# A change to a kernel

A Trainium2 kernel in Tile. Each change is traced through the code before it is run; then its result is given, and at the end why.

## The reference

~~~python
import numpy as np
import jax
import jax.numpy as jnp
def _softmax(x, axis=-1):
    return jax.nn.softmax(x, axis=axis)
def _gelu(x):
    return jax.nn.gelu(x, approximate=True)
def _silu(x):
    return jax.nn.silu(x)
def _sigmoid(x):
    return jax.nn.sigmoid(x)
def _layernorm(x, axis=-1, eps=1e-5):
    m = jnp.mean(x, axis=axis, keepdims=True)
    v = jnp.var(x, axis=axis, keepdims=True)
    return (x - m) / jnp.sqrt(v + eps)
def _scatter_add(tgt, idx, src, axis=0):
    return tgt.at[idx].add(src)
def _segment_sum(src, seg, n):
    return jax.ops.segment_sum(src, seg, n)
kernel_name = 'mk_adj_seq_d2_adj_512_3ed22e'
def setup_inputs(seed: int = 0):
    np.random.seed(seed)
    _w = jnp.asarray
    def _rec_inputs():
        import jax
        import jax.numpy as jnp
        _gk = jax.random.key(seed)
        x = 7.22e-05 + 1 * jax.random.normal(jax.random.fold_in(_gk, 1), (64, 256, 512), jnp.float32)
        _a = jax.random.bernoulli(jax.random.fold_in(_gk, 2), 0.03125, (64, 256, 256))
        _a = jnp.logical_or(_a, jnp.swapaxes(_a, -1, -2))
        _a = jnp.logical_or(_a, jnp.eye(256, dtype=bool))
        _af = _a.astype(jnp.float32)
        adj = _af
        return x, adj
    x, adj = _rec_inputs()
    def _L0_gnn_setup():
        import jax, jax.numpy as jnp
        import numpy as np
        BS, N, H = (8, 2048, 512)
        NEG_INF = -1000000000.0
        LEAKY_SLOPE = 0.01
        key = jax.random.key(seed)
        ks = jax.random.split(key, 8)
        feats = jax.random.normal(ks[0], (BS, N, H), dtype=jnp.float32)
        adj = jax.random.randint(ks[1], (BS, N, N), 0, 2).astype(jnp.float32)
        adj = jnp.maximum(adj, jnp.eye(N, dtype=jnp.float32)[None])
        s = 1.0 / np.sqrt(H)
        return {'feats': feats, 'adj_mat': adj, 'fc_w': jax.random.normal(ks[2], (H, H), dtype=jnp.float32) * s, 'fc_b': jax.random.normal(ks[3], (H,), dtype=jnp.float32) * s, 'q_w': jax.random.normal(ks[4], (1, H), dtype=jnp.float32) * s, 'q_b': jax.random.normal(ks[5], (1,), dtype=jnp.float32) * s, 'k_w': jax.random.normal(ks[6], (1, H), dtype=jnp.float32) * s, 'k_b': jax.random.normal(ks[7], (1,), dtype=jnp.float32) * s}
    _L0_gnn_all = _L0_gnn_setup()
    _L0_gnn_in = {k: v for k, v in _L0_gnn_all.items() if k in ('fc_w', 'fc_b', 'q_w', 'q_b', 'k_w', 'k_b', )}
    del _L0_gnn_all
    def _L1_gnn_setup():
        import jax, jax.numpy as jnp
        import numpy as np
        NUM_HEADS = 8
        EPS = 1e-09
        key = jax.random.key(seed)
        ks = jax.random.split(key, 8)
        B, N, D = (2, 2048, 512)
        s = 1.0 / np.sqrt(D)
        x = jax.random.normal(ks[0], (B, N, D), dtype=jnp.float32)
        adjacency = jax.random.uniform(ks[1], (B, N, N), dtype=jnp.float32)
        W_q = jax.random.normal(ks[2], (D, D), dtype=jnp.float32) * s
        W_k = jax.random.normal(ks[3], (D, D), dtype=jnp.float32) * s
        W_v = jax.random.normal(ks[4], (D, D), dtype=jnp.float32) * s
        b_q = jnp.zeros((D,), jnp.float32)
        b_k = jnp.zeros((D,), jnp.float32)
        b_v = jnp.zeros((D,), jnp.float32)
        w_g = jax.random.normal(ks[5], (2 * D,), dtype=jnp.float32) * (1.0 / np.sqrt(2 * D))
        b_g = jnp.zeros((), jnp.float32)
        return {'x': x, 'adjacency': adjacency, 'W_q': W_q, 'b_q': b_q, 'W_k': W_k, 'b_k': b_k, 'W_v': W_v, 'b_v': b_v, 'w_g': w_g, 'b_g': b_g}
    _L1_gnn_all = _L1_gnn_setup()
    _L1_gnn_in = {k: v for k, v in _L1_gnn_all.items() if k in ('W_q', 'b_q', 'W_k', 'b_k', 'W_v', 'b_v', 'w_g', 'b_g', )}
    del _L1_gnn_all
    return {
        "x": x,
        "adj": adj,
        "L0_gnn_fc_w": _L0_gnn_in["fc_w"],
        "L0_gnn_fc_b": _L0_gnn_in["fc_b"],
        "L0_gnn_q_w": _L0_gnn_in["q_w"],
        "L0_gnn_q_b": _L0_gnn_in["q_b"],
        "L0_gnn_k_w": _L0_gnn_in["k_w"],
        "L0_gnn_k_b": _L0_gnn_in["k_b"],
        "L1_gnn_W_q": _L1_gnn_in["W_q"],
        "L1_gnn_b_q": _L1_gnn_in["b_q"],
        "L1_gnn_W_k": _L1_gnn_in["W_k"],
        "L1_gnn_b_k": _L1_gnn_in["b_k"],
        "L1_gnn_W_v": _L1_gnn_in["W_v"],
        "L1_gnn_b_v": _L1_gnn_in["b_v"],
        "L1_gnn_w_g": _L1_gnn_in["w_g"],
        "L1_gnn_b_g": _L1_gnn_in["b_g"],
    }
def reference(x, adj, L0_gnn_fc_w, L0_gnn_fc_b, L0_gnn_q_w, L0_gnn_q_b, L0_gnn_k_w, L0_gnn_k_b, L1_gnn_W_q, L1_gnn_b_q, L1_gnn_W_k, L1_gnn_b_k, L1_gnn_W_v, L1_gnn_b_v, L1_gnn_w_g, L1_gnn_b_g):
    import jax
    import jax.numpy as jnp
    def _L0_gnn_ref(feats, adj_mat, fc_w, fc_b, q_w, q_b, k_w, k_b):
        import jax, jax.numpy as jnp
        import numpy as np
        BS, N, H = (8, 2048, 512)
        NEG_INF = -1000000000.0
        LEAKY_SLOPE = 0.01
        feat_proj = jnp.einsum('bnh,oh->bno', feats, fc_w) + fc_b
        q = jnp.einsum('bnh,oh->bno', feat_proj, q_w) + q_b
        k = jnp.einsum('bnh,oh->bno', feat_proj, k_w) + k_b
        logits = q + jnp.swapaxes(k, 2, 1)
        masked = logits + (1.0 - adj_mat) * NEG_INF
        masked = jnp.where(masked >= 0, masked, LEAKY_SLOPE * masked)
        atten = jax.nn.softmax(masked, axis=-1)
        out = jnp.einsum('bnm,bmh->bnh', atten, feat_proj)
        return out + feats
    def _L1_gnn_ref(x, adjacency, W_q, b_q, W_k, b_k, W_v, b_v, w_g, b_g):
        import jax, jax.numpy as jnp
        import numpy as np
        NUM_HEADS = 8
        EPS = 1e-09
        B, N, D = x.shape
        H = NUM_HEADS
        hd = D // H
        Q = (x @ W_q + b_q).reshape(B, N, H, hd)
        K = (x @ W_k + b_k).reshape(B, N, H, hd)
        V = (x @ W_v + b_v).reshape(B, N, H, hd)
        scores = jnp.einsum('bihd,bjhd->bhij', Q, K) / jnp.sqrt(jnp.float32(hd))
        a = x @ w_g[:D]
        c = x @ w_g[D:]
        soul_bias = a[:, :, None] + c[:, None, :] + b_g
        scores = scores + (soul_bias + jnp.log(adjacency + EPS))[:, None, :, :]
        attn = jax.nn.softmax(scores, axis=-1)
        out = jnp.einsum('bhij,bjhd->bihd', attn, V).reshape(B, N, D)
        return out + x
    x = _L0_gnn_ref(x, adj, L0_gnn_fc_w, L0_gnn_fc_b, L0_gnn_q_w, L0_gnn_q_b, L0_gnn_k_w, L0_gnn_k_b)
    x = _L1_gnn_ref(x, adj, L1_gnn_W_q, L1_gnn_b_q, L1_gnn_W_k, L1_gnn_b_k, L1_gnn_W_v, L1_gnn_b_v, L1_gnn_w_g, L1_gnn_b_g)
    return x
~~~

## The kernel

This version passes the check below. Parts that the changes do not touch are left out, as marked.

~~~python
from contextlib import ExitStack
import concourse.bass as bass
import concourse.tile as tile
from concourse import act_sets
from concourse import mybir
from concourse.bass import ts
from concourse.masks import make_identity
from concourse._compat import with_exitstack
F32 = mybir.dt.float32
I32 = mybir.dt.int32
AF = mybir.ActivationFunctionType
ALU = mybir.AluOpType
AX = mybir.AxisListType
ENGINES = {getattr(mybir.EngineType, e) for e in ("PE", "DVE", "Activation", "Pool", "SP")}
P = 128
# ... lines 16 to 38 left out
):
    nc = tc.nc
    NB, N, D = x.shape
    NH = 8
    HD = D // NH
    B = 32
    RS = P // 4
    NC = D // P
    TPG = N // P
    GP = 2
    T = GP * TPG
    TOK = GP * N
    NG = NB // GP
    SCALE = 1.0 / HD**0.5
    HALF = D // 2
# ... lines 54 to 56 left out
    const = ctx.enter_context(tc.tile_pool(name="const", bufs=1))
    both = [i for i, a in enumerate(act_sets.SETS) if a.name == "natural_log_exp_and_others"]
# ... lines 59 to 69 left out
    def column(src, tag, pool=const, q=nc.sync):
# ... lines 71 to 73 left out
    def row(src, tag, pool=const):
# ... lines 75 to 85 left out
            pt = psum.tile([P, 512], F32, tag="bank", name=f"pfc_{hc}")
# ... lines 87 to 94 left out
    recip0 = const.tile([P, NG, T], F32, tag="recip0", name="recip0")
    recip1 = const.tile([P, NR, GP, NC, N // B], F32, tag="recip1", name="recip1")
    def fast():
        main = ExitStack()
        with main:
            one = main.enter_context(tc.tile_pool(name="one", bufs=1))
            wts = main.enter_context(tc.tile_pool(name="wts", bufs=1))
            two = main.enter_context(tc.tile_pool(name="two", bufs=2))
            four = main.enter_context(tc.tile_pool(name="four", bufs=4))
            eight = main.enter_context(tc.tile_pool(name="eight", bufs=8))
            ps = main.enter_context(
                tc.tile_pool(name="ps", bufs=8, space=bass.MemoryType.PSUM)
            )
            def bank(name):
                return ps.tile([P, 512], F32, tag="bank", name=name)
            dram = main.enter_context(
                tc.tile_pool(name="dram", bufs=2, space=bass.MemoryType.DRAM)
            )
            drams = main.enter_context(
                tc.tile_pool(name="drams", bufs=4, space=bass.MemoryType.DRAM)
            )
            def load_adj(g):
                a_sb = one.tile([P, TPG, GP * N // B, B], F32, tag="adj", name=f"adj_{g}")
                src = af[ts(g, TOK), :].rearrange(
# ... lines 119 to 123 left out
            def load_x(g):
# ... lines 125 to 136 left out
            fc_nat = one.tile([P, T, D], F32, tag="xT", name="fc_nat")
# ... lines 138 to 181 left out
            def constant():
                both = two.tile([P, NC], F32, tag="c", name="qk_col")
# ... lines 184 to 187 left out
                pk = bank("pk")
# ... lines 189 to 195 left out
            def constants_of_projections():
                pc = bank("pc")[:, 0:HALF]
                for c in range(NC):
                    for n, (w, o) in enumerate(((wq_sb, 0), (wq_sb, 1), (wv_sb, 0), (wv_sb, 1))):
                        nc.tensor.matmul(
# ... lines 201 to 203 left out
                            skip_group_check=True,
                        )
                rows = two.tile([P, HALF], F32, tag="xt", name="pc_rows")
                nc.scalar.copy(rows, pc)
                def add():
                    pt = bank("pct")
                    for m in range(2):
                        nc.tensor.transpose(pt[:, ts(m, P)], rows[:, ts(m, P)], ident)
                    cols = pt[:, 0 : 2 * P].rearrange("p (m n r) -> p n m r", m=2, r=RS)
                    for n, col in enumerate((bq_col, bq_col, bv_col, bv_col)):
                        half = col[:, ts(n % 2, 2)]
                        nc.vector.tensor_tensor(half, half, cols[:, n, :, 0], ALU.add)
                    nc.vector.tensor_tensor(bv_col, bv_col, fcb_col, ALU.add)
# ... lines 217 to 229 left out
            def blocks_of_tokens(xT, name):
                b11, b12, b21, b22 = (block(xT, f, k) for f, k in ((0, 0), (0, 1), (1, 0), (1, 1)))
                s = one.tile([P, 4, 2, N], F32, tag="tb", name=name)
                sums = ((b12, b11), (b22, s[:, 0]), (b22, b12), (b21, s[:, 1]))
                def issue(n):
                    nc.vector.tensor_tensor(s[:, n], *sums[n], ALU.subtract)
                return {1: b11, 2: b21, 3: b22, 4: s[:, 3], 5: s[:, 0], 6: s[:, 1], 7: s[:, 2]}, issue
            def blocks_of_x1(xp, name):
# ... lines 238 to 244 left out
                s = one.tile([P, 4, TPG * HALF], F32, tag="tb", name=name)
# ... lines 246 to 248 left out
                xc = one.tile([P, 3, TPG * HALF], F32, tag="xT", name=f"{name}_c")
                def issue(n):
                    nc.vector.tensor_tensor(t[n], *sums[n], ALU.subtract)
                def copy(n):
                    nc.scalar.copy(place(xc[:, n]), (given[0], given[2], given[3])[n])
# ... lines 254 to 259 left out
                return blocks, copies, issue, copy
            class Product:
                def __init__(self, name, a, b, out, rows, bias=None):
                    self.name, self.a, self.b, self.out = name, a, b, out
                    self.rows, self.bias = rows, bias
                def add(self, n, dst, start):
                    a, b = a_w[self.a][n], self.b[n]
                    l, r = (b, a) if self.rows else (a, b)
                    for m in range(2):
                        for k in range(2):
                            o, lk, rk = dst[:, m], l[:, k], r[:, k]
                            if len(rk.shape) == 3:
                                o = o.rearrange("p (t n) -> p t n", t=TPG)
                            elif len(rk.shape) == 4:
                                o = o.rearrange("p (t a m) -> p t a m", t=TPG, m=B)
                            nc.tensor.matmul(
                                o, lhsT=lk[:, ts(m, P)] if len(lk.shape) == 2 else lk[:, m], rhs=rk,
                                start=(start and m == 0 and k == 0), stop=(m == 1 and k == 1),
                                skip_group_check=True,
                            )
                def fresh(self, n):
                    dst = bank(f"{self.name}_{n}").rearrange("p (m k) -> p m k", m=2)
                    self.add(n, dst, True)
                    return dst
                def read(self, dst, src, o):
                    if self.bias is None:
                        nc.scalar.copy(dst, src)
                        return
                    for m in range(2):
                        nc.scalar.activation(
                            dst[:, m], src[:, m], AF.Identity,
                            bias=self.bias[:, 2 * o + m : 2 * o + m + 1],
                        )
                def keep(self, src, o, n):
                    s = four.tile([P, 2, HALF], F32, tag="s", name=f"{self.name}_s{n}")
                    self.read(s, src, o)
                    return s
                def sum(self, o, k, src, s):
                    nc.vector.tensor_tensor(self.out(o, k), src, s, ALU.add)
                def p1(self):
                    self.r = self.fresh(1)
                def keep_1(self):
                    self.s1 = self.keep(self.r, 0, 1)
                def p2(self):
                    self.r1 = self.fresh(2)
                def sum_00(self):
                    self.sum(0, 0, self.r1, self.s1)
                def p6(self):
                    self.add(6, self.r, False)
                    self.s2 = self.keep(self.r, 1, 2)
                def p7(self):
                    self.r2 = self.fresh(7)
                def p5(self):
                    self.add(5, self.r, False)
                    self.s4 = self.keep(self.r, 1, 4)
                def sum_11(self):
                    self.sum(1, 1, self.r2, self.s4)
                def p3(self):
                    self.add(3, self.r, False)
                    self.read(self.out(0, 1), self.r, 0)
                def p4(self):
                    self.add(4, self.r2, False)
                def sum_10(self):
                    self.sum(1, 0, self.r2, self.s2)
            class Mixed(Product):
                def __init__(self, name, a, b, out, r):
                    super().__init__(name, a, b, out, True)
                    self.recip = r
                def keep(self, src, o, n):
                    k = n // 4
                    s = four.tile([P, 2, HALF], F32, tag="s", name=f"{self.name}_s{n}")
                    for m in range(2):
                        nc.scalar.mul(s[:, m], src[:, m], self.recip[:, TPG * k + m : TPG * k + m + 1])
                    nc.gpsimd.tensor_tensor(s, s, self.out(o, k), ALU.add)
                    return s
                def sum(self, o, k, src, s):
                    dst = self.out(o, k)
                    for m in range(2):
                        nc.vector.scalar_tensor_tensor(
                            dst[:, m], src[:, m], self.recip[:, TPG * k + m : TPG * k + m + 1],
                            s[:, m], ALU.mult, ALU.add,
                        )
                def p3(self):
                    self.r3 = self.fresh(3)
                def add_01(self):
# ... lines 345 to 350 stand in the diff
                    out=junk, in0=src, in1=w_row, scale=1.0, scalar=init,
                    op0=ALU.mult, op1=ALU.add, accum_out=dst,
                )
            v_all = one.tile([P, T, D], F32, tag="v", name="v")
            q_cols = const.tile([P, B], F32, tag="q_cols", name="q_cols")
            nc.gpsimd.memset(q_cols, 0.0)
            ALL = 2 * NC * N // B + TOK // B
            class Group:
                older = None
                def __init__(self, g):
                    self.g = g
                    self.k = two.tile([P, T], F32, tag="k", name=f"k_{g}")
                    self.q = q_cols
                def load_adj(self):
                    self.a = load_adj(self.g)
                def load_x(self):
                    self.x = load_x(self.g)
                def dot_k(self, t):
                    dot_rows(
                        self.x[:, t, :], wk_row, kqc if self.g == 0 else 0.0,
                        self.k[:, t : t + 1], f"jk_{self.g}_{t}",
                    )
                def dot_q(self, t):
                    dot_rows(
                        self.x[:, t, :], wq_row, 0.0, self.q[:, t : t + 1], f"jq_{self.g}_{t}"
                    )
                def adjt(self, mask=False):
                    g = self.g
                    self.am = two.tile([P, TPG, GP, N], F32, tag="am", name=f"am_{g}")
                    self.e0 = one.tile([P, TPG, GP, N], F32, tag="e0", name=f"e0_{g}")
                    flat = "p j g i -> p (j g i)"
                    am, e0 = self.am.rearrange(flat), self.e0.rearrange(flat)
                    nc.vector.transpose(am, self.a.rearrange("p j b c -> p (j b c)"))
                    if mask:
                        nc.vector.tensor_scalar(e0, am, 1.0, 1e9, ALU.subtract, ALU.mult)
                def mask(self):
                    flat = "p j g i -> p (j g i)"
                    am, e0 = self.am.rearrange(flat), self.e0.rearrange(flat)
                    nc.scalar.activation(e0, am, AF.Identity, bias=minus)
                    nc.scalar.activation(e0, e0, AF.Identity, bias=kqc, scale=1e9)
                def add_eps(self):
                    am = self.am.rearrange("p j g i -> p (j g i)")
                    nc.scalar.activation(am, am, AF.Identity, bias=eps)
                def queries(self):
                    pt = bank(f"qrow_{self.g}")
# ... lines 396 to 400 left out
                    self.qrow = one.tile([P, TOK], F32, tag="qrow", name=f"qrow_{self.g}")
                    nc.scalar.copy(self.qrow, pt)
                def turn_q(self):
                    self.qt = two.tile([P, B], F32, tag="qt", name=f"qt_{self.g}")
                    nc.vector.transpose(self.qt, self.q)
                def spread(self):
                    q = dram.tile([B, P // B, B], F32, tag="q", name=f"q_{self.g}")
                    nc.sync.dma_start(q.rearrange("t a r -> a t r"), self.qt)
                    self.qrow = one.tile([P, TOK], F32, tag="qrow", name=f"qrow_{self.g}")
                    nc.sync.dma_start(
                        self.qrow,
                        q[0:T].rearrange("t a r -> (t a r)").unsqueeze(0).to_broadcast([P, TOK]),
                    )
                def weights(self, jc):
                    for gr in range(GP):
                        self.logits(jc, gr)
                    self.leaky(jc)
                def logits(self, jc, gr):
                    t = gr * TPG + jc
                    eg = self.e0[:, jc, gr]
                    nc.vector.scalar_tensor_tensor(
                        eg, self.qrow[:, ts(gr, N)], self.k[:, t : t + 1], eg, ALU.add, ALU.add
                    )
                def leaky(self, jc):
# ... lines 425 to 434 stand in the diff
                        self.parts_all = two.tile(
                            [P, ALL], F32, tag="part", name=f"part0_{self.g}"
                        )
                    else:
                        self.parts_all = self.older.part_all
                    nc.vector.transpose(self.es0t, self.es0)
                def part_0(self):
                    nc.vector.tensor_reduce(
                        self.parts_all[:, ALL - TOK // B : ALL],
                        self.es0t.rearrange("p (m c) -> p m c", c=B), AX.X, ALU.add,
                    )
                def recip(self):
                    lo = ALL - TOK // B
                    first = lo if self.older is None else 0
                    all_sums = bank(f"rc_{self.g}")[:, 0:ALL]
                    nc.tensor.matmul(
                        all_sums[:, first:ALL], lhsT=every, rhs=self.parts_all[:, first:ALL],
                        start=True, stop=True,
                    )
# ... lines 454 to 456 left out
                    tot = one.tile([P, T], F32, tag="tot0", name=f"tot0_{self.g}")
                    for q in range(P // B):
                        rows = slice(q * B, (q + 1) * B)
                        nc.scalar.copy(
                            tot[rows, :], pt[rows, :].rearrange("p (t q) -> p q t", q=P // B)[:, q]
                        )
                    nc.vector.reciprocal(recip0[:, self.g, :], tot)
                def sums(self):
                    sm = bank(f"sm0_{self.g}")[:, 0:P]
                    for jc in range(TPG):
                        for t in range(T):
                            gr, ic = divmod(t, TPG)
                            nc.tensor.matmul(
                                sm[ts(t, RS), :], lhsT=ones[:, 0, :], rhs=self.e0[:, jc, gr, ts(ic, P)],
                                start=(jc == 0), stop=(jc == TPG - 1), tile_position=(0, t * RS),
                            )
                    self.sms = one.tile([P, P], F32, tag="oTs", name=f"sms_{self.g}")
                    nc.scalar.copy(self.sms, sm)
                def recip_of_sums(self):
                    pt = bank(f"rc_{self.g}")[:, 0:P]
                    nc.tensor.transpose(pt, self.sms, ident)
# ... lines 478 to 505 stand in the diff
                    fp = v_all
                    for t in range(T):
                        pt = bank(f"xTp_{g}_{t}")
                        for c in range(NC):
                            nc.tensor.transpose(pt[:, ts(c, P)], self.x[:, t, ts(c, P)], ident)
                        nc.vector.tensor_copy(
                            xT[:, :, ts(t, P)], pt.rearrange("p (c n) -> p c n", c=NC)
                        )
                        if t == 0:
                            spread_rows(rows_qk)
                    fcT = transposed_weights(fc_nat, wts, ps, nc.scalar.copy)
                    for t in range(T):
                        self.dot_q(t)
                    def product(t):
                        pp = bank(f"fp_{g}_{t}")
                        for c in range(NC):
                            nc.tensor.matmul(
                                pp, lhsT=xT[:, c, ts(t, P)], rhs=fcT[:, c, :],
                                start=(c == 0), stop=(c == NC - 1),
                            )
                        nc.scalar.copy(fp[:, t, :], pp)
# ... lines 527 to 529 left out
                    for t in range(T):
                        self.dot_k(t)
                    self.adjt(True)
# ... lines 533 to 535 left out
                    self.add_eps()
# ... lines 537 to 546 left out
                    self.begin()
                    sums = blocks_of_weights(wv_sb, "v") + blocks_of_weights(fcT, "fc")
                    for t in range(T):
                        gr, ic = divmod(t, TPG)
                        po = bank(f"x1p_{g}_{t}")
                        for j in range(TPG):
                            nc.tensor.matmul(
                                po, lhsT=self.e0[:, j, gr, ts(ic, P)], rhs=fp[:, gr * TPG + j, :],
# ... lines 555 to 558 left out
                        nc.vector.scalar_tensor_tensor(
                            self.x[:, t, :], po, recip0[:, g, t : t + 1], self.x[:, t, :],
                            ALU.mult, ALU.add,
# ... lines 562 to 565 left out
                def begin(self):
                    g = self.g
                    def to(dst):
                        return lambda o, k: block(dst, o, k)
                    def to_v(o, k):
                        return self.v[:, TPG * k : TPG * (k + 1), o * HALF : (o + 1) * HALF]
                    self.d = {}
                    self.e, self.esum, self.oTs, self.sms1, self.osb = {}, {}, {}, {}, {}
                    self.x1T = one.tile([P, 2, GP, TPG * HALF], F32, tag="x1T", name=f"x1T_{g}")
                    self.c = two.tile([P, T], F32, tag="c", name=f"c_{g}")
                    self.qT = one.tile([P, NC, TOK], F32, tag="qT", name=f"qT_{g}")
                    self.kT = one.tile([P, NC, TOK], F32, tag="kT", name=f"kT_{g}")
                    self.v = v_all
                    b, c, self.xsum, self.copy = blocks_of_x1(self.x1T, f"t1b_{g}")
                    self.pv = Product(f"pv_{g}", "v", c, to_v, True)
                    self.pq = Product(f"pq_{g}", "q", b, to(self.qT), False, bq_col)
                    self.pk = Product(f"pk_{g}", "k", b, to(self.kT), False)
                def turn_x(self, o, k):
                    x1 = self.x[:, TPG * k : TPG * (k + 1), o * HALF : (o + 1) * HALF]
                    xt = two.tile([P, TPG * HALF], F32, tag="xt", name=f"xt_{self.g}_{o}{k}")
                    nc.vector.transpose(
                        xt.rearrange("p (q n m) -> p n q m", q=P // B, m=B), x1
                    )
                    self.xt = xt
                def put(self, o, k):
                    d = drams.tile([P, TPG * HALF], F32, tag="x1", name=f"xd_{self.g}_{o}{k}")
                    nc.sync.dma_start(d, self.xt)
                    self.d[o, k] = d
                def fetch(self, o, k):
                    src = self.d[o, k].rearrange("(a r) (q n) -> q r a n", r=B, q=P // B)
                    dst = self.x1T[:, o, k].rearrange("(q r) (a n) -> q r a n", r=B, a=P // B)
# ... lines 597 to 610 left out
                def keys(self, t):
# ... lines 612 to 614 left out
                def residual(self, gr):
# ... lines 616 to 626 left out
                def turn_residual(self, gr):
# ... lines 628 to 632 left out
                def scores(self, u):
# ... lines 634 to 656 left out
                def factor(self, u, jc):
# ... lines 658 to 662 left out
                def both(self, u):
                    self.esum[u] = one.tile([P, 2, 2, N], F32, tag="es", name=f"es_{self.g}_{u}")
                    nc.vector.tensor_tensor(self.esum[u], self.e[u, 0], self.e[u, 1], ALU.add)
                def attend(self, gr):
                    g = self.g
                    tag = "adj" if g == NG - 1 and gr == 0 else "oTs"
                    self.oTs[gr] = one.tile([P, 2, 512], F32, tag=tag, name=f"oTs_{g}_{gr}")
# ... lines 670 to 684 left out
                def est(self, u):
# ... lines 686 to 692 left out
                def part_of(self, u):
# ... lines 694 to 697 left out
                def totals_0(self):
                    half = NC * N // B // 2
# ... lines 700 to 706 left out
                def ratios_0(self):
# ... lines 708 to 716 left out
                def ratios(self, gr):
# ... lines 718 to 724 left out
                def sums_of_e(self, gr):
                    g = self.g
                    sm = bank(f"sm_{g}_{gr}")[:, 0:N]
                    for hg in range(2):
                        for jc in range(TPG):
                            for n in range(4):
                                nc.tensor.matmul(
# ... lines 732 to 734 left out
                                    tile_position=(0, n * RS), skip_group_check=True,
                                )
                    self.sms1[gr] = two.tile([P, N], F32, tag="xt", name=f"sms1_{g}_{gr}")
                    nc.scalar.copy(self.sms1[gr], sm)
                def turn(self, gr):
                    g = self.g
                    self.osb[gr] = one.tile([P, NC * N], F32, tag="osb", name=f"osb_{g}_{gr}")
                    nc.vector.transpose(self.osb[gr], self.oTs[gr].rearrange("p a i -> p (a i)"))
                def ratios_r(self, gr):
                    g, nb = self.g, N // B
                    rc = two.tile([P, 2, nb], F32, tag="rc", name=f"rc_{g}_{gr}")
# ... lines 746 to 754 left out
                def divide(self, gr):
# ... lines 756 to 763 left out
                def complete(self, gr):
                    nc.vector.tensor_tensor(self.xb[gr], self.osb[gr], self.xb[gr], ALU.add)
                    self.osb[gr] = self.xb[gr]
                def ratios_t(self, gr):
                    self.st = one.tile([P, N], F32, tag="es", name=f"st_{self.g}_{gr}")
                    nc.vector.transpose(self.st, self.sms1[gr])
                def finish(self, gr, hg):
                    g, nb = self.g, N // B
                    if hg == 0:
                        self.osb[gr] = one.tile(
                            [P, NC * N], F32, tag=("e0", "osb")[gr], name=f"osb_{g}_{gr}"
# ... lines 775 to 778 left out
                    nc.vector.transpose(o, self.oTs[gr][:, hg, :])
# ... lines 780 to 782 left out
                    nc.vector.tensor_tensor(o, o, self.xb[gr][:, ts(hg, 512)], ALU.add)
                    if hg == 1:
                        self.store(gr, gr == 0)
                def store(self, gr, last=False):
                    queues = 2 * (nc.sync, nc.scalar) if last else 4 * (nc.sync,)
                    dst = of[ts(self.g * GP + gr, N), :].rearrange(
                        "(b r) (n q c) -> q r n b c", r=B, q=P // B, c=B
                    )
                    src = self.osb[gr].rearrange("p (n b c) -> p n b c", n=NC, c=B)
                    for q in range(P // B):
                        queues[q].dma_start(dst[q], src[q * B : (q + 1) * B])
            def in_range(lo, hi, name):
                n0, n1 = (hi - lo) * T, (hi - lo) * GP * NC * N // B
                ok = one.tile([P, n0 + n1], F32, tag="junk", name=f"ok_{name}")
                for src, a, b in ((recip0[:, lo:hi].rearrange("p g t -> p (g t)"), 0, n0),
                                  (recip1[:, (lo + 1) % NR : (lo + 1) % NR + hi - lo].rearrange(
                                      "p g a h b -> p (g a h b)"), n0, n0 + n1)):
                    nc.vector.tensor_scalar(ok[:, a:b], src, R_LOW, None, ALU.is_ge)
                    nc.vector.scalar_tensor_tensor(
                        ok[:, a:b], src, R_HIGH, ok[:, a:b], ALU.is_le, ALU.mult
                    )
                okp = const.tile([P, 1], F32, tag=f"okp_{name}", name=f"okp_{name}")
                nc.vector.tensor_reduce(okp, ok, AX.X, ALU.min)
                if "all" in checked:
                    nc.vector.tensor_tensor(okp, okp, checked["all"], ALU.min)
                checked["all"] = okp
            FIRST = """
                F.features_first
                F.pq.p1 F.pq.keep_1 F.copy:0 F.pk.p1 F.pk.keep_1 F.pv.p1 F.pv.keep_1 F.keys:2 F.keys:3
                F.xsum:0 F.keys:0 F.xsum:1 F.keys:1 X.load_x X.load_adj F.xsum:2 F.pq.p6
                F.pq.p7 F.pq.p2 F.pq.sum_00 F.xsum:3 X.dot_q:0 X.dot_q:1
                F.pq.p5 F.pk.p6 F.pq.sum_11 F.pq.p3 X.dot_q:2 X.dot_q:3 X.turn_q X.spread
                F.pq.p4 F.pq.sum_10 F.copy:1 F.copy:2 X.adjt X.dot_k:0 X.dot_k:1
                F.pk.p7 F.pk.p5 F.pk.sum_11 F.residual:0 X.dot_k:2 F.pk.p2 F.pk.sum_00 X.dot_k:3
                F.turn_residual:0 F.pk.p3 F.pk.p4 F.pk.sum_10 X.mask X.add_eps
                F.pv.p6 F.pv.p7 X.logits:0:0 X.logits:0:1 X.logits:1:0 X.leaky:0 X.logits:1:1
# ... lines 819 to 845 stand in the diff
                A.part_of:3 F.pv.p6 F.scores:2 F.scores:3 F.scores:0 F.scores:1 F.pv.p7
                A.totals:1 F.pv.p5 F.pv.p3 F.residual:1 F.factor:2:0 F.factor:2:1
                F.factor:3:0 F.factor:3:1 F.factor:0:0 F.factor:0:1 F.factor:1:0 F.pv.sum_11
                A.ratios:1 F.factor:1:1 A.divide:1 A.complete:1 A.store:1 F.turn_residual:1
                F.sums_of_e:1 F.sums_of_e:0 F.attend:1 F.ratios_t:1 F.ratios_r:1
                F.ratios_t:0 F.ratios_r:0 F.pv.p2 check_ranges F.pv.sum_00 F.pv.p4
                turn_checked F.finish:1:0 F.pv.sum_10 F.finish:1:1 F.attend:0 flag_ready
                F.finish:0:0 F.finish:0:1
            """
            def check_ranges():
                in_range(NG - NCHECK, NG, "last")
            def turn_checked():
                checked["row"] = bank("pok")[0:1, 0:P]
                nc.tensor.transpose(checked["row"], checked["all"], ident)
            def flag_ready():
                oks = one.tile([1, 2], F32, tag="oks", name="oks")
                nc.vector.tensor_reduce(oks[:, 0:1], checked["row"], AX.X, ALU.min)
                nc.vector.tensor_copy(flag, oks[:, 0:1])
            checked = {}
            def step(d, a, f, n, own):
                f.older = d
                groups = {"D": d, "A": a, "F": f, "X": n}
                pieces = (FIRST if a is None else STEP).split()
                if n is None:
                    pieces = pieces[: pieces.index("F.pk.p4") + 1] + LAST.split()
# ... lines 871 to 882 left out
            with tc.manual_schedule(engines=ENGINES):
                f = Group(0)
                f.x, f.a = x_0, adj_0
                warm = bank("warm")
# ... lines 887 to 892 left out
                for g in range(NG):
                    n = Group(g + 1) if g + 1 < NG else None
                    def check():
                        if d is not None and d.g % NCHECK == 1:
                            in_range(max(d.g + 1 - NCHECK, 0), d.g + 1, f"{d.g}")
                    own = {
                        "check": check, "check_ranges": check_ranges, "turn_checked": turn_checked,
# ... lines 900 to 903 left out
    def general(pool):
        w = dict(
            fcb_row=row(fc_b, "fcb_row", pool), bv_row=row(b_v, "bv_row", pool),
            wga_row=row(w_g[0:D], "wga_row", pool), wgc_row=row(w_g[D : 2 * D], "gwgc_row", pool),
# ... lines 908 to 914 left out
        with tc.tile_pool(name="gwps", bufs=2, space=bass.MemoryType.PSUM) as wps:
            fcT = transposed_weights(fc_nat, pool, wps, nc.vector.tensor_copy)
        with tc.For_i(0, NG, 1) as g, ExitStack() as stack:
            one = stack.enter_context(tc.tile_pool(name="gone", bufs=1))
            ps = stack.enter_context(
                tc.tile_pool(name="gps", bufs=4, space=bass.MemoryType.PSUM)
            )
            def bank(name):
                return ps.tile([P, 512], F32, tag="gbank", name=name)
            def tile_of(shape, name):
                return one.tile([P, *shape], F32, tag=name, name=name)
            tok = bass.ds(g * TOK, TOK)
            x_sb = tile_of([T, D], "gx")
# ... lines 928 to 930 left out
            def transposed(src, name):
                dst = tile_of([NC, TOK], name)
                for c in range(NC):
                    pt = bank(f"{name}p{c}")
                    for t in range(T):
                        nc.tensor.transpose(pt[:, ts(t, P)], src[:, t, ts(c, P)], ident)
                    nc.vector.tensor_copy(dst[:, c, :], pt)
                return dst
            def product(dst, lhsT, rhs):
                for c in range(NC):
                    nc.tensor.matmul(
                        dst, lhsT=lhsT(c), rhs=rhs(c), start=(c == 0), stop=(c == NC - 1)
                    )
            def dots(src, w_row, init, name):
                dst = tile_of([T], name)
# ... lines 946 to 952 left out
            def as_row(col, name):
# ... lines 954 to 958 left out
                dst = tile_of([TOK], name)
# ... lines 960 to 965 left out
            xT = transposed(x_sb, "gxT")
# ... lines 967 to 970 left out
            e0 = tile_of([T, N], "ge0")
# ... lines 972 to 974 left out
            for t in range(T):
                pf = bank(f"gpf{t}")
# ... lines 977 to 1031 left out
            for t in range(T):
                j0 = (t // TPG) * TPG
                for h in range(NH):
# ... lines 1035 to 1042 left out
                    s1 = tile_of([1], "gs1")
# ... lines 1044 to 1065 left out
    with tc.If(fine == 0):
        with tc.tile_pool(name="gw", bufs=1) as pool:
# ... lines 1068 to 1097 left out
~~~

## The check

Each version is built for the chip and then run in the instruction-level simulator with its race detector on. The run must end, and the outputs must be finite and agree with the reference within bounds. A version can fail by a data race, a semaphore race, a deadlock, NaN or inf, wrong values, a read of memory that it has not written, or a refusal by the build. The simulator fills memory that was never written with NaN and refuses most reads of bytes that still belong to an earlier tile. Tile gives a tile its slot at its first write; tiles of one tag take their slots in the order in which the code first writes them, while other ready work may be reordered; a deadlock over slots is found when the kernel is built.

## Change 1, to the kernel above

~~~diff
--- before.py
+++ after.py
@@ -345,6 +345,51 @@
                     self.sum(0, 1, self.r, self.out(0, 1))
                 def sum_01(self):
                     self.sum(0, 1, self.r3, self.out(0, 1))
+            class Mix:
+                def __init__(self, name, a, b, out):
+                    self.name, self.a, self.b, self.out = name, a, b, out
+                def add(self, n, dst, start):
+                    for g in range(GP):
+                        for m in range(2):
+                            nc.tensor.matmul(
+                                dst[:, g, m], lhsT=self.a[n][:, g, ts(m, P)], rhs=self.b[n][:, g],
+                                start=(start and g == 0 and m == 0), stop=(g == GP - 1 and m == 1),
+                                skip_group_check=True,
+                            )
+                def fresh(self, n):
+                    dst = bank(f"{self.name}_{n}").rearrange("p (g m k) -> p g m k", g=GP, m=2)
+                    self.add(n, dst, True)
+                    return dst
+                def keep(self, src, n):
+                    s = four.tile([P, GP, 2, N // 2], F32, tag="s", name=f"{self.name}_s{n}")
+                    nc.scalar.copy(s, src)
+                    return s
+                def sum(self, o, k, src, s):
+                    nc.vector.tensor_tensor(self.out(o, k), src, s, ALU.add)
+                def p1(self):
+                    self.r = self.fresh(1)
+                    self.s1 = self.keep(self.r, 1)
+                def p7(self):
+                    self.r2 = self.fresh(7)
+                    self.s7 = self.keep(self.r2, 7)
+                def p6(self):
+                    self.add(6, self.r, False)
+                    self.s2 = self.keep(self.r, 2)
+                def p2(self):
+                    self.r1 = self.fresh(2)
+                def sum_00(self):
+                    self.sum(0, 0, self.r1, self.s1)
+                def p5(self):
+                    self.add(5, self.r, False)
+                def sum_11(self):
+                    self.sum(1, 1, self.r, self.s7)
+                def p4(self):
+                    self.add(4, self.r2, False)
+                def sum_10(self):
+                    self.sum(1, 0, self.r2, self.s2)
+                def p3(self):
+                    self.add(3, self.r, False)
+                    nc.scalar.copy(self.out(0, 1), self.r)
             def dot_rows(src, w_row, init, dst, name):
                 junk = one.tile([P, D], F32, tag="junk", name=name)
                 nc.vector.tensor_tensor_reduce(
@@ -425,10 +470,6 @@
                     e = self.e0[:, jc].rearrange("p g i -> p (g i)")
                     nc.vector.scalar_tensor_tensor(e, e, 0.01, e, ALU.mult, ALU.max)
                     nc.scalar.activation(e, e, AF.Exp)
-                def add_tiles(self):
-                    self.es0 = two.tile([P, TOK], F32, tag="xt", name=f"es0_{self.g}")
-                    e0, es0 = self.e0, self.es0.rearrange("p (g i) -> p g i", g=GP)
-                    nc.vector.tensor_tensor(es0, e0[:, 0], e0[:, 1], ALU.add)
                 def turn_0(self):
                     self.es0t = two.tile([P, TOK], F32, tag="xt", name=f"es0t_{self.g}")
                     if self.older is None:
@@ -478,28 +519,54 @@
                     nc.vector.reciprocal(
                         recip0[:, self.g, :], pt.rearrange("p (t r) -> p t r", t=T)[:, :, 0]
                     )
-                def mix(self, c):
+                def begin_mix(self):
+                    g, half = self.g, N // 2
+                    self.yT = one.tile([P, NC, TOK], F32, tag="xT", name=f"yT_{g}")
+                    self.xs = one.tile([P, 4, GP, HALF], F32, tag="tb", name=f"xs_{g}")
+                    self.et = one.tile([P, 3, GP, half], F32, tag="oTs", name=f"et_{g}")
+                    self.es0 = two.tile([P, TOK], F32, tag="xt", name=f"es0_{g}")
+                    x = self.x.rearrange("p (g j) (f d) -> p f j g d", j=TPG, f=2)
+                    self.xb11, self.xb12, self.xb21, self.xb22 = (
+                        x[:, f, j] for f, j in ((0, 0), (0, 1), (1, 0), (1, 1))
+                    )
+                    self.eb11, self.eb12, self.eb21, self.eb22 = (
+                        self.e0[:, j, :, ts(i, half)] for j, i in ((0, 0), (0, 1), (1, 0), (1, 1))
+                    )
+                    es0 = self.es0.rearrange("p (g i n) -> p i g n", g=GP, n=half)
+                    xs, et = self.xs, self.et
+                    self.sums_x = (
+                        (xs[:, 0], self.xb21, self.xb22, ALU.subtract),
+                        (xs[:, 1], self.xb11, xs[:, 0], ALU.subtract),
+                        (xs[:, 2], self.xb21, self.xb11, ALU.subtract),
+                        (xs[:, 3], self.xb12, xs[:, 1], ALU.subtract),
+                    )
+                    self.sums_e = (
+                        (et[:, 0], self.eb12, self.eb11, ALU.subtract),
+                        (et[:, 1], self.eb22, et[:, 0], ALU.add),
+                        (et[:, 2], self.eb21, et[:, 1], ALU.subtract),
+                        (es0[:, 0], self.eb11, self.eb21, ALU.add),
+                        (es0[:, 1], self.eb12, self.eb22, ALU.add),
+                    )
+                    a = {1: self.xb11, 2: self.xb12, 3: xs[:, 3], 4: self.xb22, 5: xs[:, 0],
+                         6: xs[:, 1], 7: xs[:, 2]}
+                    b = {1: self.eb11, 2: self.eb21, 3: self.eb22, 4: et[:, 2], 5: et[:, 0],
+                         6: et[:, 1], 7: es0[:, 1]}
+                    yT = self.yT.rearrange("p (f m) (g k n) -> p f k g m n", f=2, g=GP, n=half)
+                    self.y = Mix(f"y_{g}", a, b, lambda o, k: yT[:, o, k])
+                def sum_x(self, n):
+                    dst, l, r, op = self.sums_x[n]
+                    nc.gpsimd.tensor_tensor(dst, l, r, op)
+                def sum_e(self, n):
+                    dst, l, r, op = self.sums_e[n]
+                    nc.vector.tensor_tensor(dst, l, r, op)
+                def begin_features(self):
                     g = self.g
-                    if c == 0:
-                        def of_tokens(src):
-                            return lambda o, k: src[
-                                :, TPG * k : TPG * (k + 1), o * HALF : (o + 1) * HALF
-                            ]
-                        self.yT = one.tile([P, NC, TOK], F32, tag="xT", name=f"yT_{g}")
-                        b, self.ysum = blocks_of_tokens(self.yT, f"tb_{g}")
-                        self.pf = Mixed(
-                            f"pf_{g}", "fc", b, of_tokens(self.x), recip0[:, g, :]
-                        )
-                    y = bank(f"y_{g}_{c}")
-                    for gr in range(GP):
-                        for j in range(TPG):
-                            nc.tensor.matmul(
-                                y[:, ts(gr, N)], lhsT=self.x[:, gr * TPG + j, ts(c, P)],
-                                rhs=self.e0[:, j, gr, :],
-                                start=(gr == 0 and j == 0), stop=(gr == GP - 1 and j == TPG - 1),
-                                skip_group_check=True,
-                            )
-                    nc.scalar.copy(self.yT[:, c, :], y)
+                    def of_tokens(src):
+                        return lambda o, k: src[
+                            :, TPG * k : TPG * (k + 1), o * HALF : (o + 1) * HALF
+                        ]
+                    b, self.ysum = blocks_of_tokens(self.yT, f"tb_{g}")
+                    self.pf = Mixed(f"pf_{g}", "fc", b, of_tokens(self.x), recip0[:, g, :])
                 def features_first(self):
                     g = self.g
                     xT = one.tile([P, NC, TOK], F32, tag="qT", name=f"xT_{g}")
@@ -819,27 +886,7 @@
                 F.pv.p5 F.pv.p2 F.pv.sum_11 X.leaky:1 F.pv.p3 F.pv.p4 F.pv.sum_00 F.pv.sum_10
             """
             STEP = """
-                F.begin F.add_tiles F.turn_0 A.scores:0 A.factor:0:0 A.factor:0:1 F.part_0
-                A.both:0 A.scores:1 A.factor:1:1 A.scores:2 A.scores:3 F.mix:0 A.factor:1:0
-                A.factor:2:0 F.mix:1 A.factor:2:1 A.factor:3:1 F.recip F.ysum:0 F.mix:2
-                F.mix:3 A.factor:3:0 D.ratios:1 F.ysum:1 D.divide:1 A.est:0 F.pf.p1 F.ysum:2
-                A.both:1 F.pf.p2 F.pf.keep_1 F.pf.sum_00 F.turn_x:0:0 F.ysum:3 F.put:0:0
-                F.pf.p6 F.pf.p7 A.part_of:0 A.residual:1 F.pf.p5 F.pf.add_01 F.pf.p3
-                F.fetch:0:0 F.pf.sum_01 F.pf.sum_11 F.turn_x:1:1 F.put:1:1 F.turn_x:0:1
-                A.attend:0 A.est:1 D.complete:1 A.part_of:1 A.turn:0 F.put:0:1 A.attend:1
-                F.copy:0 F.fetch:0:1 A.totals_0 A.ratios_0 F.pf.p4 F.fetch:1:1 F.pf.sum_10
-                F.pq.p1 F.turn_x:1:0 F.put:1:0 F.fetch:1:0 A.both:2 F.xsum:0 F.pq.keep_1
-                F.keys:2 F.pk.p1 F.pk.keep_1 F.xsum:1 F.xsum:2 F.keys:3 A.est:2 D.store:1
-                F.keys:0 A.divide:0 F.pv.p1 F.keys:1 F.pv.keep_1 F.pq.p6 F.pq.p7 F.pq.p2
-                A.complete:0 X.load_x F.pq.sum_00 A.part_of:2 F.pq.p5 F.pq.sum_11 F.pk.p6
-                F.copy:2 F.xsum:3 A.turn_residual:1 F.pq.p3 F.pq.p4 A.both:3 X.load_adj
-                X.dot_q:0 X.dot_q:1 F.pq.sum_10 X.dot_q:2 F.copy:1 X.dot_q:3 X.turn_q
-                A.turn:1 X.dot_k:0 F.pk.p7 F.pk.p5 F.pk.sum_11 X.dot_k:1 X.adjt F.pk.p2
-                X.mask F.pk.p3 F.pk.p4 X.spread X.dot_k:2 X.dot_k:3 check F.pv.p6 A.est:3
-                F.pk.sum_00 F.pv.p7 X.logits:1:1 F.pv.p5 F.residual:0 F.pv.p2 F.pk.sum_10
-                A.part_of:3 X.add_eps X.logits:0:0 X.logits:0:1 F.pv.sum_11 F.pv.p3
-                X.leaky:0 X.logits:1:0 X.leaky:1 F.pv.sum_00 A.store:0 F.turn_residual:0
-                F.pv.p4 F.pv.sum_10
+                F.begin_mix F.sum_x:0 F.sum_e:3 F.sum_e:4 F.sum_e:0 F.turn_0 F.sum_x:1 F.sum_e:1 F.part_0 F.sum_x:2 F.sum_e:2 F.sum_x:3 A.scores:0 A.factor:0:0 A.factor:0:1 A.both:0 A.scores:1 A.factor:1:1 A.scores:2 A.scores:3 F.y.p1 F.y.p7 F.y.p6 F.y.p2 F.y.sum_00 F.y.p5 F.y.sum_11 F.y.p4 F.y.sum_10 F.recip D.ratios:1 D.divide:1 F.y.p3 F.begin_features F.pf.p2 F.pf.p1 F.pf.keep_1 F.ysum:2 F.ysum:0 F.ysum:1 F.pf.p7 F.pf.sum_00 F.begin F.turn_x:0:0 F.put:0:0 F.pf.p6 F.ysum:3 F.pf.p3 F.pf.p5 F.pf.add_01 F.pf.sum_11 F.turn_x:1:1 F.fetch:0:0 F.put:1:1 F.pf.sum_01 F.turn_x:0:1 A.factor:1:0 A.factor:2:0 A.factor:2:1 A.factor:3:1 A.factor:3:0 A.est:0 A.both:1 A.part_of:0 A.residual:1 A.attend:0 A.est:1 D.complete:1 A.part_of:1 A.turn:0 F.put:0:1 A.attend:1 F.copy:0 F.fetch:0:1 A.totals_0 A.ratios_0 F.pf.p4 F.fetch:1:1 F.pf.sum_10 F.pq.p1 F.turn_x:1:0 F.put:1:0 F.fetch:1:0 A.both:2 F.xsum:0 F.pq.keep_1 F.keys:2 F.pk.p1 F.pk.keep_1 F.xsum:1 F.xsum:2 F.keys:3 A.est:2 D.store:1 F.keys:0 A.divide:0 F.pv.p1 F.keys:1 F.pv.keep_1 F.pq.p6 F.pq.p7 F.pq.p2 A.complete:0 X.load_x F.pq.sum_00 A.part_of:2 F.pq.p5 F.pq.sum_11 F.pk.p6 F.copy:2 F.xsum:3 A.turn_residual:1 F.pq.p3 F.pq.p4 A.both:3 X.load_adj X.dot_q:0 X.dot_q:1 F.pq.sum_10 X.dot_q:2 F.copy:1 X.dot_q:3 X.turn_q A.turn:1 X.dot_k:0 F.pk.p7 F.pk.p5 F.pk.sum_11 X.dot_k:1 X.adjt F.pk.p2 X.mask F.pk.p3 F.pk.p4 X.spread X.dot_k:2 X.dot_k:3 check F.pv.p6 A.est:3 F.pk.sum_00 F.pv.p7 X.logits:1:1 F.pv.p5 F.residual:0 F.pv.p2 F.pk.sum_10 A.part_of:3 X.add_eps X.logits:0:0 X.logits:0:1 F.pv.sum_11 F.pv.p3 X.leaky:0 X.logits:1:0 X.leaky:1 F.pv.sum_00 A.store:0 F.turn_residual:0 F.pv.p4 F.pv.sum_10
             """
             LAST = """
                 F.pk.sum_00 F.pk.sum_10 F.residual:0 A.store:0 F.turn_residual:0 A.est:3
~~~

### Trace

1. The diff, in order.
 - New class `Mix`: seven-product block multiply; three `bank` tiles, three tiles of tag "s".
 - `add_tiles` removed; its `es0` moves to `begin_mix`.
 - `mix` removed. `begin_mix` makes `yT` (tag "xT"), `xs` ("tb"), `et` ("oTs"), `es0` ("xt") and block views; `sum_x` (GpSimd) and `sum_e` (Vector) are added; `begin_features` takes over `pf`.
 - `STEP` is rewritten: the y products come before the `pf` products, `F.begin` comes after `F.pf.sum_00`, and five `A.factor` pieces come later.

2. Algebra. Let a = x blocks (feature half, token half) and b = e0 blocks (token half, query half). `sums_x` gives S0 = a21−a22, S1 = a11−a21+a22, S2 = a21−a11, S3 = a12−a11+a21−a22. `sums_e` gives E0 = b12−b11, E1 = b22+b12−b11, E2 = b21−E1, and the column sums b11+b21 and b12+b22. The tables pair S0·E0 (5), S1·E1 (6), S2·(b12+b22) (7), S3·b22 (3), a22·E2 (4).
 - P1+P6 = a11b22+a11b12−a21b22−a21b12+a21b11+a22b22+a22b12−a22b11.
 - Adding P5 gives U = a11b22+a11b12−a21b22+a22b22. U+P7 = a21b12+a22b22, the right block 22. U+P3 = a11b12+a12b22, the right block 12.
 - P1+P6+P7+P4 = a21b11+a22b21, the right block 21. P1+P2 is block 11.

3. Does the code collect those sums at the right moments? Order: `p1 p7 p6 p2 sum_00 p5 sum_11 p4 sum_10 ... p3`. `s1` is copied from `r` before `p6` adds. `s7` is copied from `r2` before `p4` adds. `s2` is P1+P6, copied before `p5`. `sum_11` reads `self.r` = U plus `s7`, before `p3` adds. `sum_10` reads `r2` = P7+P4 plus `s2`. All four agree with step 2.

4. Shapes. x is [128, T=4, 512]; `"p (g j) (f d) -> p f j g d"` sends t = 2g+j to (g, j), the same index as the old `gr * TPG + j`. A block is [128, 2, 256], and `[:, g, ts(m, P)]` is [128,128]. `e0[:, j, :, ts(i, 128)]` is [128, 2, 128], so each rhs has 128 columns. `dst[:, g, m]` is columns (2g+m)·128 onward: four runs fill 512 fp32, one 2 KiB bank. Output view `"p (f m) (g k n) -> p f k g m n"`: feature chunk 2f+m, token 256g+128k+n, which is where the old `y[:, ts(gr, N)]` copy put it. Each Vector operand has at most three free dimensions.

5. PSUM bits: do the four regions of a bank disturb one another? `start` holds only for g=0, m=0 of a fresh product. The Trainium skill's PSUM page says the first flagged matmul clears the whole bank's bits and an unflagged one overwrites where clear and adds where set. So (0,1), (1,0), (1,1) overwrite on the fresh pass, and the later `add(..., False)` accumulates in all four. Nothing flagged touches that bank again before release.

6. Operand rules. `sum_x` uses only SBUF on GpSimd, as that engine needs. `sum` has one PSUM input and one SBUF input. `scalar.copy` from PSUM to fp32 SBUF is legal. Every view begins at partition 0, so no quadrant mismatch arises.

7. Does any tag deadlock?
 - "tb" (one slot): the previous group's `t1b` is last read by the previous step's products; `xs` is first written by `F.sum_x:0` and last read by `F.y.p3`; `tb_g` is first written by `F.ysum:2`, after it; `t1b_g` by `F.xsum:0`, after `F.pf.p4`. Both sizes are 2048 floats.
 - "oTs" (one slot): the old owner is read by `F.turn_residual:0` of the previous step. `et` is last read by `F.y.p4`; the next writer is `A.attend:0`, later. 768 floats fit in 1024.
 - "xT": `yT` is first written by `F.y.sum_00`. Its next owner, `xc`, is written by `F.copy:0`; the only later feature product, `F.pf.p4`, takes `s[:, 3]`, in "tb", so `yT` is free by then.
 - "xt" (two slots): `es0` stays until `F.y.p7`, `es0t` until `F.part_0`; the next printed writer is `F.turn_x:0:0`, far later.
 - "s" (four slots): y holds at most three, all read by `sum_10`, before `pf.keep_1`.

8. Banks. y has r, r2 and r1 open, 3 of 8. `F.recip` adds its own with only y's `r` left. `pf` has at most r1, r, r2, r3, and `sum_00` frees r1 before `F.pf.p3`. At `A.attend:0` only `r2` remains, as in the old list. The lines of `scores` and `factor` are left out; whether the delayed factors hold PSUM is not printed. `both` adds `self.e[u, 0]` and `self.e[u, 1]` into a 1024-float tile, two banks' worth per operand, so eight such operands could not all sit in eight banks; that points to SBUF.

9. Is `F.begin` now too late? It creates `self.d`, `x1T`, `qT`, `pq`, `pk`, `pv`. The first users are `F.put:0:0` (`self.d`), `F.fetch:0:0` and `F.copy:0`, all after it. `turn_x` itself needs only `self.x`. `features_first` still calls `begin` for group 0, which never runs `begin_mix`.

10. The reordered `pf` pieces. `p2` and `p1` read `yT`; by then `F.y.sum_00/11/10` and `p3` have written all four blocks. `ysum:2`, then 0, then 1: entry 1 needs `s[:, 0]`, written. `p7` needs s2, `p6` s1, `p5` s0, `p4` s3 by `ysum:3`: each earlier. `keep_1` needs `recip0`, written in `F.recip`. `add_01` reads `r` after `p5`; `p3` fills its own `r3`, so moving it ahead of `p5` changes nothing. x is overwritten first by `sum_00`, after every y product has read it.

11. `put` takes the latest `self.xt`: 0:0, then 1:1, then 0:1 each reach `put` before another `turn_x`. `A.est:0` precedes `A.both:1`, which reuses the one "es" slot. `A.factor:1:0` precedes `A.both:1`; all factors precede `A.attend:0` and `X.adjt`.

12. Are all sums of e0 still formed? `es0[:, 0]` and `es0[:, 1]` are written by `sum_e:3` and `sum_e:4`, both ahead of `F.turn_0`, together equal to the old add over both token halves. The cut `pieces.index("F.pk.p4")` still finds its word, and every old piece except `F.add_tiles` and the `F.mix` pieces occurs in the new list.

13. Rounding: could differing exp scales lose small columns? The logits are sums of two terms of about unit spread, and leaky keeps negative ones near exp(0). Weights lie roughly between 1 and a few thousand, so fp32 cancellation costs about 1e-3 in an unnormalised sum at worst, less after division.

14. Weighing. No fault follows from the printed lines. The riskiest new access is `et` in the single "oTs" slot; it closes because `F.y.p4` precedes `A.attend:0`. The residual risk lies in unprinted `factor`, `est` and `step` lines and in the tolerance. The forecast is a pass.

Verdict before the run: it passes the check (chance of passing: 87 in 100).

### Result

The version passed the check.

## Why change 1 passed

A near version produced NaN or inf:

~~~text
NonfiniteError: dt.float32@sc_1_2_0_1_1184_set:[[512, 128], [1, 512]]_acted has 1 nonfinite elements, 0.00152587890625%
~~~

From that version to this one:

~~~diff
--- before.py
+++ after.py
@@ -887,5 +887,5 @@
             """
             STEP = """
-                F.begin_mix F.sum_x:0 F.sum_e:3 F.sum_e:4 F.sum_e:0 F.turn_0 F.sum_x:1 F.sum_e:1 F.part_0 F.sum_x:2 F.sum_e:2 F.sum_x:3 A.scores:0 A.factor:0:0 A.factor:0:1 A.both:0 A.scores:1 A.factor:1:1 A.scores:2 A.scores:3 F.y.p1 F.y.p7 F.y.p6 F.y.p2 F.y.sum_00 F.y.p5 F.y.sum_11 F.y.p4 F.y.sum_10 F.recip D.ratios:1 D.divide:1 F.y.p3 F.begin_features F.pf.p2 F.pf.p1 F.pf.keep_1 F.ysum:2 F.ysum:0 F.ysum:1 F.pf.p7 F.pf.sum_00 F.begin F.turn_x:0:0 F.put:0:0 F.pf.p6 F.ysum:3 F.pf.p3 F.pf.add_01 F.pf.p5 F.pf.sum_11 F.turn_x:1:1 F.fetch:0:0 F.put:1:1 F.pf.sum_01 F.turn_x:0:1 A.factor:1:0 A.factor:2:0 A.factor:2:1 A.factor:3:1 A.factor:3:0 A.est:0 A.both:1 A.part_of:0 A.residual:1 A.attend:0 A.est:1 D.complete:1 A.part_of:1 A.turn:0 F.put:0:1 A.attend:1 F.copy:0 F.fetch:0:1 A.totals_0 A.ratios_0 F.pf.p4 F.fetch:1:1 F.pf.sum_10 F.pq.p1 F.turn_x:1:0 F.put:1:0 F.fetch:1:0 A.both:2 F.xsum:0 F.pq.keep_1 F.keys:2 F.pk.p1 F.pk.keep_1 F.xsum:1 F.xsum:2 F.keys:3 A.est:2 D.store:1 F.keys:0 A.divide:0 F.pv.p1 F.keys:1 F.pv.keep_1 F.pq.p6 F.pq.p7 F.pq.p2 A.complete:0 X.load_x F.pq.sum_00 A.part_of:2 F.pq.p5 F.pq.sum_11 F.pk.p6 F.copy:2 F.xsum:3 A.turn_residual:1 F.pq.p3 F.pq.p4 A.both:3 X.load_adj X.dot_q:0 X.dot_q:1 F.pq.sum_10 X.dot_q:2 F.copy:1 X.dot_q:3 X.turn_q A.turn:1 X.dot_k:0 F.pk.p7 F.pk.p5 F.pk.sum_11 X.dot_k:1 X.adjt F.pk.p2 X.mask F.pk.p3 F.pk.p4 X.spread X.dot_k:2 X.dot_k:3 check F.pv.p6 A.est:3 F.pk.sum_00 F.pv.p7 X.logits:1:1 F.pv.p5 F.residual:0 F.pv.p2 F.pk.sum_10 A.part_of:3 X.add_eps X.logits:0:0 X.logits:0:1 F.pv.sum_11 F.pv.p3 X.leaky:0 X.logits:1:0 X.leaky:1 F.pv.sum_00 A.store:0 F.turn_residual:0 F.pv.p4 F.pv.sum_10
+                F.begin_mix F.sum_x:0 F.sum_e:3 F.sum_e:4 F.sum_e:0 F.turn_0 F.sum_x:1 F.sum_e:1 F.part_0 F.sum_x:2 F.sum_e:2 F.sum_x:3 A.scores:0 A.factor:0:0 A.factor:0:1 A.both:0 A.scores:1 A.factor:1:1 A.scores:2 A.scores:3 F.y.p1 F.y.p7 F.y.p6 F.y.p2 F.y.sum_00 F.y.p5 F.y.sum_11 F.y.p4 F.y.sum_10 F.recip D.ratios:1 D.divide:1 F.y.p3 F.begin_features F.pf.p2 F.pf.p1 F.pf.keep_1 F.ysum:2 F.ysum:0 F.ysum:1 F.pf.p7 F.pf.sum_00 F.begin F.turn_x:0:0 F.put:0:0 F.pf.p6 F.ysum:3 F.pf.p3 F.pf.p5 F.pf.add_01 F.pf.sum_11 F.turn_x:1:1 F.fetch:0:0 F.put:1:1 F.pf.sum_01 F.turn_x:0:1 A.factor:1:0 A.factor:2:0 A.factor:2:1 A.factor:3:1 A.factor:3:0 A.est:0 A.both:1 A.part_of:0 A.residual:1 A.attend:0 A.est:1 D.complete:1 A.part_of:1 A.turn:0 F.put:0:1 A.attend:1 F.copy:0 F.fetch:0:1 A.totals_0 A.ratios_0 F.pf.p4 F.fetch:1:1 F.pf.sum_10 F.pq.p1 F.turn_x:1:0 F.put:1:0 F.fetch:1:0 A.both:2 F.xsum:0 F.pq.keep_1 F.keys:2 F.pk.p1 F.pk.keep_1 F.xsum:1 F.xsum:2 F.keys:3 A.est:2 D.store:1 F.keys:0 A.divide:0 F.pv.p1 F.keys:1 F.pv.keep_1 F.pq.p6 F.pq.p7 F.pq.p2 A.complete:0 X.load_x F.pq.sum_00 A.part_of:2 F.pq.p5 F.pq.sum_11 F.pk.p6 F.copy:2 F.xsum:3 A.turn_residual:1 F.pq.p3 F.pq.p4 A.both:3 X.load_adj X.dot_q:0 X.dot_q:1 F.pq.sum_10 X.dot_q:2 F.copy:1 X.dot_q:3 X.turn_q A.turn:1 X.dot_k:0 F.pk.p7 F.pk.p5 F.pk.sum_11 X.dot_k:1 X.adjt F.pk.p2 X.mask F.pk.p3 F.pk.p4 X.spread X.dot_k:2 X.dot_k:3 check F.pv.p6 A.est:3 F.pk.sum_00 F.pv.p7 X.logits:1:1 F.pv.p5 F.residual:0 F.pv.p2 F.pk.sum_10 A.part_of:3 X.add_eps X.logits:0:0 X.logits:0:1 F.pv.sum_11 F.pv.p3 X.leaky:0 X.logits:1:0 X.leaky:1 F.pv.sum_00 A.store:0 F.turn_residual:0 F.pv.p4 F.pv.sum_10
             """
             LAST = """
~~~

The place that the near version broke is the shared PSUM tile `self.r` in the features product. `Product.p1` opens it, `p6` and `p5` add to it, and `add_01` runs `self.sum(0, 1, self.r, self.out(0, 1))`, which folds it into `x`. Block 01 needs P1+P6+P5, with P3 added separately from `self.r3` by `sum_01`. So `add_01` must follow `p5`.

The passing `STEP` holds `F.pf.p3 F.pf.p5 F.pf.add_01`; the starting kernel had `F.pf.p5 F.pf.add_01 F.pf.p3`. `p3` may move, because `Mixed.p3` fills its own `r3`. `add_01` may not.

The near version swapped only those two pieces: `F.pf.p3 F.pf.add_01 F.pf.p5`. It read `r` with P1+P6 alone, so P5 never reached `self.out(0, 1)`, while `sum_11` still got it through `s4`. No wait can catch this: dependencies follow the written order, so the wrong order is a legal program. The block was wrong but not yet nonfinite. The message reports one nonfinite element in a 128 by 512 activation of `sc_1_2_0_1_1184_set`; likely this is group 1's scores overflowing in an exponential, since `scores` is left out. Group 1 is the first whose features go through `STEP`; group 0 uses `features_first`.

The rule comes from the code's own algebra.

On a chip. No chip run of this version is shown, and a pass in the simulator leaves that open.

The trace in hindsight. The forecast was right. Step 10 decided it: "`add_01` reads `r` after `p5`" is exactly the order that the near version broke, and the step also gives the reason why `p3` could move.

Step 13 is false: "Weights lie roughly between 1 and a few thousand". Masked entries get -1e9, become about -1e7 after the factor 0.01 in `leaky`, and their `AF.Exp` is 0, so most weights are 0. The bound of about 1e-3 there was a guess; the result settles that the rounding stays within the check.

Step 8 inferred from `both` that the delayed factors hold no PSUM, with `scores` and `factor` left out; the pass settles that the build found no slot deadlock.

To carry over. When pieces of a seven-product scheme are reordered around a shared accumulator, list for each read which products must already be in it, and check every read against the new order, since a read placed too early is still a well-synchronised program.
